# A change to a kernel

A Trainium2 kernel in raw Bass. Each change is traced through the code before it is run; then its result is given, and at the end why.

## The inputs

The reference program's inputs, by name, type and shape:

~~~text
x: float32 [16, 56, 128]
ctx_1024: float32 [16, 1500, 128]
mask_BxSxS2_if1: int32 [16, 56, 1500]
g_xattn: float32 [1]
g_ffn: float32 [1]
L0_xattn_qw: float32 [128, 128]
L0_xattn_qb: float32 [128]
L0_xattn_kw: float32 [128, 128]
L0_xattn_kb: float32 [128]
L0_xattn_vw: float32 [128, 128]
L0_xattn_vb: float32 [128]
L0_xattn_ow: float32 [128, 128]
L0_xattn_ob: float32 [128]
L0_ffn_gate_w: float32 [128, 8]
L0_ffn_bias: float32 [8]
L0_ffn_up_w: float32 [8, 128, 512]
L0_ffn_up_b: float32 [8, 512]
L0_ffn_down_w: float32 [8, 512, 128]
L0_ffn_down_b: float32 [8, 128]
L0_ffn_sw_up: float32 [128, 512]
L0_ffn_sb_up: float32 [512]
L0_ffn_sw_down: float32 [512, 128]
L0_ffn_sb_down: float32 [128]
~~~

## The kernel

This version passes the check below. Parts that the changes do not touch are left out, as marked.

~~~python
from contextlib import ExitStack
import numpy as np
import concourse.bass as bass
from concourse import mybir
ALU = mybir.AluOpType
ACT = mybir.ActivationFunctionType
F32 = mybir.dt.float32
F16 = mybir.dt.float16
I32 = mybir.dt.int32
AX = mybir.AxisListType
P = 128
B, S, D, H = 16, 56, 128, 16
DH = D // H
NK = 1500
HK = NK // 2
KT = 12
KLAST = NK - (KT - 1) * P
PAIRS = H // 2
QW = 2 * S
HQ = H * S
TOK = B * S
TT = TOK // P
MROW = 64
ONEROW = 96
QSPLIT = ONEROW - MROW
NR = S + 1
ROWS = MROW + NR
NCH = 3
CH = 512
NB = 3
VW = DH + 1
CG = 4
CW = 32
HG = 3
WIDE = CG * HG
VPAD = VW * (H - 1) + CW
BIG = 32768.0
E = 8
NE = E + 1
HID = 4 * D
HC = HID // P
EPS = 1e-5
HALF = TOK // 2
W_SCALE = 64.0
H_SCALE = 64.0
def constants():
# ... lines 47 to 57 left out
    onehot[0:NR] = np.tile(skip.astype(np.float16) * np.float16(BIG), (1, B))
    rank = np.tile(np.arange(E, 0, -1, dtype=np.float32), (P, TT))
# ... lines 60 to 66 left out
def flamingo_kernel(nc, d, out):
    with ExitStack() as ctx:
        def sb(name, shape, dt=F32):
            return ctx.enter_context(nc.sbuf_tensor(name, shape, dt))
        def sem(name):
            return ctx.enter_context(nc.semaphore(name))
        c_f32 = sb("c_f32", [P, P + 2 * P + HG])
        ident = c_f32[:, 0:P]
# ... lines 75 to 78 left out
        ones_h = sb("ones_h", [P, P], F16)
# ... lines 80 to 91 left out
        ctxT = sb("ctxT", [P, NB, NK])
        k_raw = sb("k_raw", [P, NK])
        zero = sb("zero", [P, 1])
        k_hi = sb("k_hi", [P, NK], F16)
        k_lo = sb("k_lo", [P, NK], F16)
        keys = sb("keys", [P, NB, PAIRS, NK], F16)
# ... lines 98 to 103 left out
        probs = sb("probs", [P, 3, HQ])
# ... lines 105 to 107 left out
        x_tok = sb("x_tok", [P, TT, D])
# ... lines 109 to 111 left out
        up_bias = sb("up_bias", [P, NE * HC])
        down_b = sb("down_b", [NE, D])
        down_bs = sb("down_bs", [NE, D])
        up_w = sb("up_w", [P, 2, HID])
        down_w = sb("down_w", [P, 2, HC, D])
# ... lines 117 to 120 left out
        acc = attn[:, 1, :].rearrange("p (t d) -> p t d", d=D)
# ... lines 122 to 125 left out
        topv = sb("topv", [P, 2, TT])
# ... lines 127 to 129 left out
        tmpv = sb("tmpv", [P, TT])
        route = sb("route", [P, NE, TT])
        routeT = sb("routeT", [NE, TOK])
        spent, at = keys[:, :, :, :].rearrange("p u a k -> p (u a k)"), 0
        hid = spent[:, at:at + 4 * HC * TOK].rearrange("p (v x c t) -> p v x c t", v=2, x=2, c=HC)
        at += 4 * HC * TOK
        up_p = spent[:, at:at + 4 * HID].rearrange("p (v x n) -> p v x n", v=2, x=2)
        at += 4 * HID
        down_p = spent[:, at:at + 4 * HID].rearrange("p (v x n) -> p v x n", v=2, x=2)
        at += 4 * HID
        xn_p = spent[:, at:at + 2 * TOK].rearrange("p (x t) -> p x t", x=2)
        at += 2 * TOK
        w_all = spent[:, at:at + 4 * TOK].bitcast(F32).rearrange("p (v t) -> p v t", v=2)
        hid_raw = [probs[:, c, :] for c in range(HC - 1)] + [ctxT[:, 0, 0:TOK]]
        route_dram = nc.dram_tensor("route_dram", (NE, TOK), F32, kind="Internal").ap()
        ring = ctx.enter_context(nc.psum_tensor("ring", [P, 3, 512], F32))
        st = ctx.enter_context(nc.psum_tensor("st", [P, 2, 2, 512], F32))
        pv = ctx.enter_context(nc.psum_tensor("pv", [P, 512], F32))
# ... lines 148 to 158 left out
        ffn_consts gates_tanh projected x1_done ffn_stats ffn_var ffn_ln_done xn_turned xn_copied
        gate_made score_raw score_done route_step route_done route_turned route_copied
        up_made gelu_done weighted hid_hi_done hid_lo_done down_made up_hi_split up_split down_hi_split down_split
        down_b_scaled xn_hi_done xn_split route_stored mixed mix_copied mix_turned out_step out_ready out_stored
# ... lines 163 to 166 left out
        keys_placed = [sem(f"s_keys_placed{u}") for u in range(NB)]
        up_loaded = [sem(f"s_up_loaded{u}") for u in range(2)]
        w_all_loaded = [sem(f"s_w_all_loaded{u}") for u in range(2)]
        down_loaded = [sem(f"s_down_loaded{u}") for u in range(2)]
        block = ctx.enter_context(nc.Block())
        def turn(k, u):
            return k - u + 2
        def buf(b, off):
            return (b[1] + off) % NB
        def lap(b, off):
            return b[2] + (b[1] + off) // NB
        def known(k, below):
            return isinstance(k, int) and k < below
        def has(k, off):
            return not isinstance(k, int) or 0 <= k + off < B
        def tile_keys(j):
            return P if j < KT - 1 else KLAST
        def chunk(c):
            return slice(c * CH, min((c + 1) * CH, NK))
        def width(c):
            return chunk(c).stop - c * CH
        S_STEPS, at = [], 0
# ... lines 189 to 192 left out
        SCORES = PAIRS * NCH
        K_STEPS, ANY_STEP, ATTN_STEP, V_STEPS, TURN_STEP = (0, 1, 2), 3, 4, (5, 6, 7), 11
        NORM_STEP, RECIP_STEP = 2, 4
# ... lines 196 to 322 left out
        LAG = 2
# ... lines 324 to 438 left out
        def dve_recip(dve, b):
            k, u, t = b
            dve.wait_ge(s["spread_made"], k)
            nc.vector.reciprocal(recip[:, :, :].rearrange("p r q -> p (r q)"),
                                 misc[:, 0:2 * S]).then_inc(s["recip_done"], 1)
# ... lines 444 to 483 left out
        def pool_attn(pool, b):
            k, u, t = b
            pool.wait_ge(s["recip_done"], k)
            nc.gpsimd.tensor_tensor(attn[:, :, bass.ds((k - 1) * S, S)], sums[:, :, :], recip[:, :, :],
                                    ALU.mult).then_inc(s["attn_stored"], 1)
# ... lines 489 to 499 left out
        def units(eng, unit, setup={}):
            for k in range(-2, B):
                if k in setup:
                    setup[k]()
                unit(eng, (k, k % NB, k // NB))
        mix_banks = [ring[:, 0, :], ring[:, 1, :]]
        xn_banks = [ring[:, 2, :], pv[:, :]]
        TILES = [range(0, 4), range(4, TT)]
        def sp_expert(sp, e, v):
            if e >= 2:
                sp.wait_ge(s["up_split"], e - 1)
            sp.dma_start(up_w[:, v, :], d["up_w"][bass.ds(e, 1), :, :].rearrange("e k i -> k (e i)"))\
                .then_inc(up_loaded[v], 16)
            if e >= 2:
                sp.wait_ge(s["down_split"], e - 1)
            sp.dma_start(down_w[:, v, :, :],
                         d["down_w"][bass.ds(e, 1), :, :].rearrange("e (c i) h -> i (e c) h", c=HC))\
                .then_inc(down_loaded[v], 16)
        def sp_route(sp, e, v):
            if e >= 3:
                sp.wait_ge(s["weighted"], HC * (e - 1))
            sp.dma_start(w_all[:, v, :], route_dram[e].unsqueeze(0).to_broadcast([P, TOK]))\
                .then_inc(w_all_loaded[v], 16)
        def dve_split(dve, e, v, raw, parts, loaded, used, hi_split, split):
            dve.wait_ge(loaded[v], 8 * turn(e, v))
            if not isinstance(e, int) or e >= 2:
                dve.wait_ge(used, HC * (e - 1))
            nc.vector.tensor_scalar(parts[:, v, 0, :], raw, W_SCALE, None, ALU.mult).then_inc(hi_split, 1)
            dve.wait_ge(hi_split, e + 1)
            nc.vector.scalar_tensor_tensor(out=parts[:, v, 1, :], in0=raw, scalar=W_SCALE, in1=parts[:, v, 0, :],
                                           op0=ALU.mult, op1=ALU.subtract).then_inc(split, 1)
        def dve_split_up(dve, e, v):
            dve_split(dve, e, v, up_w[:, v, :], up_p, up_loaded, s["up_made"], s["up_hi_split"], s["up_split"])
        def dve_split_down(dve, e, v):
            dve_split(dve, e, v, down_w[:, v, :, :].rearrange("p c h -> p (c h)"), down_p, down_loaded,
                      s["down_made"], s["down_hi_split"], s["down_split"])
        def pe_up(pe, e, v, c):
            if c == 0:
                pe.wait_ge(s["up_split"], e + 1)
            if not isinstance(e, int) or e >= 1 or c >= 2:
                pe.wait_ge(s["gelu_done"], HC * e + c - 1)
            for n, (w, x) in enumerate(((0, 0), (0, 1), (1, 0))):
                for h in range(2):
                    mm = nc.tensor.matmul(st[:, c % 2, h, 0:HALF], up_p[:, v, w, c * P:(c + 1) * P],
                                          xn_p[:, x, h * HALF:(h + 1) * HALF], start=(n == 0), stop=(n == 2))
            mm.then_inc(s["up_made"], 1)
        def act_gelu(act, e, v, c):
            act.wait_ge(s["up_made"], HC * e + c + 1)
            if not isinstance(e, int) or e >= 1:
                act.wait_ge(s["hid_lo_done"], HC * (e - 1) + c + 1)
            nc.scalar.activation(hid_raw[c].rearrange("p (h t) -> p h t", h=2), st[:, c % 2, :, 0:HALF],
                                 ACT.Gelu, bias=up_bias[:, bass.ds(e * HC + c, 1)],
                                 scale=1 / W_SCALE).then_inc(s["gelu_done"], 1)
        def dve_weight(dve, e, v, c):
            dve.wait_ge(s["gelu_done"], HC * e + c + 1)
            if isinstance(e, int) and e == 0:
                nc.vector.tensor_scalar(hid_raw[c], hid_raw[c], H_SCALE, None,
                                        ALU.mult).then_inc(s["weighted"], 1)
                return
            if c == 0:
                dve.wait_ge(w_all_loaded[v], 8 * (e + v))
            nc.vector.scalar_tensor_tensor(out=hid_raw[c], in0=hid_raw[c], scalar=H_SCALE,
                                           in1=w_all[:, v, :], op0=ALU.mult, op1=ALU.mult).then_inc(s["weighted"], 1)
        def dve_expert(dve, e, v):
            last = isinstance(e, int) and e == NE - 1
            for c in range(HC):
                dve_weight(dve, e, v, c)
                if c == 1 and not last:
                    dve_split_up(dve, e + 1 if isinstance(e, int) else dve.snap(e + 1), 1 - v)
                if c == 3 and not last:
                    dve_split_down(dve, e + 1 if isinstance(e, int) else dve.snap(e + 1), 1 - v)
        def act_expert(act, e, v):
            before = e - 1 if isinstance(e, int) else act.snap(e - 1)
            for c in range(HC):
                act_gelu(act, e, v, c)
                if c > 0:
                    act_hid_hi(act, e, v, c - 1)
                elif not known(e, 1):
                    act_hid_hi(act, before, 1 - v, HC - 1)
        def act_hid_hi(act, e, v, c):
            act.wait_ge(s["weighted"], HC * e + c + 1)
            if not isinstance(e, int) or e >= 2:
                act.wait_ge(s["down_made"], HC * (e - 2) + c + 1)
            nc.scalar.activation(hid[:, v, 0, c, :], hid_raw[c], ACT.Copy).then_inc(s["hid_hi_done"], 1)
        def pool_hid_lo(pool, e, v, c):
            pool.wait_ge(s["hid_hi_done"], HC * e + c + 1)
            nc.gpsimd.tensor_tensor(hid[:, v, 1, c, :], hid_raw[c], hid[:, v, 0, c, :],
                                    ALU.subtract).then_inc(s["hid_lo_done"], 1)
        def pe_down(pe, e, v, c):
            pe.wait_ge(s["hid_lo_done"], HC * e + c + 1)
            if c == 0:
                pe.wait_ge(s["down_split"], e + 1)
            for n, (w, x) in enumerate(((0, 0), (0, 1), (1, 0))):
                for h in range(2):
                    mm = nc.tensor.matmul(mix_banks[h][:, 0:HALF], down_p[:, v, w, c * P:(c + 1) * P],
                                          hid[:, v, x, c, h * HALF:(h + 1) * HALF],
                                          start=(isinstance(e, int) and e == 0 and c == 0 and n == 0), stop=False,
                                          skip_group_check=True)
            mm.then_inc(s["down_made"], 1)
        def dve_layer_norm(dve, stats, var, normed_tiles):
            for t in range(TT):
                nc.vector.bn_stats(ln_stat[:, t, :], x_tok[:, t, :]).then_inc(stats, 1)
            for t in range(TT):
                dve.wait_ge(stats, TT + t)
                nc.vector.bn_aggr(ln_mv[:, t, :], ln_stat[:, t, :]).then_inc(stats, 1)
            dve.wait_ge(stats, 2 * TT)
# ... lines 606 to 614 left out
        def _(sp):
            sp.dma_start(x_tok[:, :, :], d["x"].rearrange("b q d -> (b q) d").rearrange("(t p) d -> p t d", p=P))\
                .then_inc(s["x_loaded"], 16)
            sp_load_ctx(sp, 0, 0)
            sp_load_mask(sp, 0)
            sp.dma_start(c_rows[:, :], d["c_rows"]).then_inc(s["consts_loaded"], 16)
            sp.dma_start(ow_rows[:, :, :], d["ow"]).then_inc(s["consts_loaded"], 16)
            sp.dma_start(o_bias[:, :], d["ob"].unsqueeze(0)).then_inc(s["consts_loaded"], 16)
            sp.wait_ge(s["ones_set"], 2)
            sp.dma_start(keys[ONEROW:ONEROW + 1, :, :, :].rearrange("r u p k -> r (u p) k"),
                         ones_row[:, :].unsqueeze(1).to_broadcast([1, NB * PAIRS, NK])).then_inc(s["ones_placed"], 16)
            sp.wait_ge(s["q_split"], 1)
            sp.wait_ge(s["queries_zeroed"], 2)
            for h in range(2):
                for r in range(4):
                    sp.dma_start(queries[32 * h + r:32 * h + 32:4, :, h, :, :].rearrange("i p b q -> i p (b q)"),
                                 (q_lo if r >= 2 else q_hi)[64 * h:64 * h + 64, :]).then_inc(s["queries_placed"], 16)
            sp_load_ctx(sp, 1, 1)
            sp_load_ctx(sp, 2, 2)
            sp.dma_start(gate_w[:, :], d["gate_w"]).then_inc(s["ffn_consts"], 16)
            sp.dma_start(gate_b[:, :], d["gate_b"].unsqueeze(0).to_broadcast([P, E])).then_inc(s["ffn_consts"], 16)
            sp.dma_start(up_bias[:, :], d["up_b"]).then_inc(s["ffn_consts"], 16)
            sp.dma_start(down_b[:, :], d["down_b"]).then_inc(s["ffn_consts"], 16)
            sp.dma_start(rank[:, :], d["c_rank"]).then_inc(s["ffn_consts"], 16)
            sp_expert(sp, 0, 0)
            sp_expert(sp, 1, 1)
            units(sp, sp_unit)
            sp_expert(sp, 2, 0)
            sp.wait_ge(s["route_copied"], 2)
            sp.dma_start(route_dram[:, :], routeT[:, :]).then_inc(s["route_stored"], 16)
            sp.wait_ge(s["route_stored"], 16)
            sp_route(sp, 1, 1)
            sp_route(sp, 2, 0)
            for e in range(3, NE):
                sp_expert(sp, e, e % 2)
                sp_route(sp, e, e % 2)
            x_out = out.rearrange("b q d -> (b q) d").rearrange("(t p) d -> p t d", p=P)
            for h in range(2):
                sp.wait_ge(s["out_ready"], h + 1)
                t0, t1 = TILES[h][0], TILES[h][-1] + 1
                sp.dma_start(x_out[:, t0:t1, :], acc[:, t0:t1, :]).then_inc(s["out_stored"], 16)
            sp.wait_ge(s["out_stored"], 32)
        NFFN = 5
        NCONST = 3
        @block.scalar
        def _(act):
            nc.scalar.dma_start(w_qkv[:, :, :], d["qkv"]).then_inc(s["weights_loaded"], 16)
            nc.scalar.dma_start(c_f32[:, :], d["c_f32"]).then_inc(s["weights_loaded"], 16)
            nc.scalar.dma_start(biases[:, :], d["biases"]).then_inc(s["weights_loaded"], 16)
            nc.scalar.dma_start(ident_h[:, :], d["c_ident_h"]).then_inc(s["weights_loaded"], 16)
            nc.scalar.dma_start(queries[MROW:P, :, :, :, :].rearrange("r p h b q -> r (p h) (b q)"),
                                d["c_onehot"].unsqueeze(1).to_broadcast([P - MROW, H, TOK])).then_inc(s["onehot_loaded"], 16)
            act.wait_ge(s["ln_stats"], 2 * TT + 1)
            nc.scalar.activation(ln_rstd[:, :], ln_rstd[:, :], ACT.Sqrt).then_inc(s["ln_var"], 1)
            act.wait_ge(s["weights_loaded"], 64)
            def split_queries():
                for h in range(2):
                    w = P * len(TILES[h])
                    act.wait_ge(s["ln_turned"], h + 1)
                    nc.scalar.activation(lnT[:, 4 * P * h:4 * P * h + w], st[:, 0, h, 0:w],
                                         ACT.Copy).then_inc(s["ln_copied"], 1)
                act.wait_ge(s["q_scaled"], 1)
                nc.scalar.activation(q_hi[:, :], q_raw, ACT.Copy).then_inc(s["q_hi_done"], 1)
            units(act, act_unit, {-2: split_queries})
            act.wait_ge(s["ffn_consts"], 16 * NFFN)
            nc.scalar.activation(tanh_g[:, :], gates[:, :], ACT.Tanh).then_inc(s["gates_tanh"], 1)
            act.wait_ge(s["ffn_stats"], 2 * TT + 1)
            nc.scalar.activation(ln_rstd[:, :], ln_rstd[:, :], ACT.Sqrt).then_inc(s["ffn_var"], 1)
            for h in range(2):
                w = P * len(TILES[h])
                act.wait_ge(s["xn_turned"], h + 1)
                nc.scalar.activation(xnT[:, 4 * P * h:4 * P * h + w], xn_banks[h][:, 0:w],
                                     ACT.Copy).then_inc(s["xn_copied"], 1)
                nc.scalar.activation(xn_p[:, 0, 4 * P * h:4 * P * h + w], xn_banks[h][:, 0:w],
                                     ACT.Copy).then_inc(s["xn_hi_done"], 1)
            act.wait_ge(s["score_raw"], 1)
            nc.scalar.activation(score[:, :, :], score[:, :, :], ACT.Sigmoid).then_inc(s["score_done"], 1)
            act_expert(act, 0, 0)
            for h in range(2):
                w = P * len(TILES[h])
                act.wait_ge(s["route_turned"], h + 1)
                nc.scalar.activation(routeT[:, 4 * P * h:4 * P * h + w], xn_banks[h][0:NE, 0:w],
                                     ACT.Copy).then_inc(s["route_copied"], 1)
            act_expert(act, 1, 1)
            act_expert(act, 2, 0)
            for e in range(3, NE):
                act_expert(act, e, e % 2)
            act_hid_hi(act, NE - 1, 0, HC - 1)
            act.wait_ge(s["mixed"], 1)
            nc.scalar.activation(xnT[:, 0:HALF], mix_banks[0][:, 0:HALF], ACT.Copy,
                                 scale=1 / (W_SCALE * H_SCALE)).then_inc(s["mix_copied"], 1)
        @block.tensor
        def _(pe):
# ... lines 708 to 751 left out
            for t in range(TT):
                mm = nc.tensor.matmul(ring[:, 1, t * E:(t + 1) * E], xnT[:, t * P:(t + 1) * P], gate_w[:, :],
                                      start=True, stop=True)
            mm.then_inc(s["gate_made"], 1)
            pe.wait_ge(s["xn_split"], 2)
            for c in range(HC):
                pe_up(pe, 0, 0, c)
            pe.wait_ge(s["route_done"], 1)
            for h in range(2):
                for i, t in enumerate(TILES[h]):
                    mm = nc.tensor.transpose(xn_banks[h][0:NE, i * P:(i + 1) * P], route[:, :, t], ident)
                mm.then_inc(s["route_turned"], 1)
            for c in range(HC):
                pe_up(pe, 1, 1, c)
                pe_down(pe, 0, 0, c)
            for e in range(2, NE):
                for c in range(HC):
                    pe_up(pe, e, e % 2, c)
                    pe_down(pe, e - 1, (e - 1) % 2, c)
            for c in range(HC):
                pe_down(pe, NE - 1, 0, c)
            pe.wait_ge(s["route_copied"], 2)
            pe.wait_ge(s["down_b_scaled"], 1)
            for h in range(2):
                nc.tensor.matmul(mix_banks[h][:, 0:HALF], down_bs[:, :], routeT[:, h * HALF:(h + 1) * HALF],
                                 start=False, stop=True, skip_group_check=True).then_inc(s["mixed"], 1)
            for h in range(2):
                pe.wait_ge(s["mix_copied"], 2)
                for i, t in enumerate(TILES[h]):
                    mm = nc.tensor.transpose(st[:, 0, h, i * P:(i + 1) * P], xnT[:, t * P:(t + 1) * P], ident)
                mm.then_inc(s["mix_turned"], 1)
        @block.vector
        def _(dve):
            nc.vector.memset(ones_row[:, :], 1.0).then_inc(s["ones_set"], 1)
            nc.vector.memset(ones_h[:, :], 1.0).then_inc(s["ones_set"], 1)
            dve.wait_ge(s["x_loaded"], 16)
            dve_layer_norm(dve, s["ln_stats"], s["ln_var"], s["ln_done"])
# ... lines 789 to 800 left out
            nc.vector.tensor_tensor(ow_rows[0:1, 0, :], pv[0:1, 0:D], o_bias[:, :],
                                    ALU.add).then_inc(s["bias_added"], 1)
            units(dve, dve_unit)
            dve_norm(dve, (B, B % NB, B // NB))
            dve_recip(dve, (B, B % NB, B // NB))
            for e in range(2):
                dve_split_up(dve, e, e)
                dve_split_down(dve, e, e)
            dve.wait_ge(s["gates_tanh"], 1)
            for h in range(2):
                t0, t1 = TILES[h][0], TILES[h][-1] + 1
                dve.wait_ge(s["projected"], h + 1)
                nc.vector.scalar_tensor_tensor(out=x_tok[:, t0:t1, :].rearrange("p t d -> p (t d)"),
                                               in0=mix_banks[h][:, 0:(t1 - t0) * P], scalar=tanh_g[:, 0:1],
# ... lines 815 to 818 left out
            for h in range(2):
                cols = slice(4 * P * h, 4 * P * h + P * len(TILES[h]))
                dve.wait_ge(s["xn_hi_done"], h + 1)
                nc.vector.tensor_tensor(xn_p[:, 1, cols], xn_banks[h][:, 0:P * len(TILES[h])], xn_p[:, 0, cols],
                                        ALU.subtract).then_inc(s["xn_split"], 1)
            nc.vector.tensor_scalar(down_bs[:, :], down_b[:, :], W_SCALE * H_SCALE, None,
                                    ALU.mult).then_inc(s["down_b_scaled"], 1)
            dve.wait_ge(s["gate_made"], 1)
            nc.vector.tensor_tensor(score[:, :, :], ring[:, 1, 0:TT * E].rearrange("p (t e) -> p t e", e=E),
                                    gate_b[:, :].unsqueeze(1).to_broadcast([P, TT, E]),
                                    ALU.add).then_inc(s["score_raw"], 1)
            dve.wait_ge(s["score_done"], 1)
            steps = [0]
            def then(op):
                op.then_inc(s["route_step"], 1)
                steps[0] += 1
                dve.wait_ge(s["route_step"], steps[0])
            def over_experts(v):
                return v.unsqueeze(2).to_broadcast([P, TT, E])
            rank3 = rank[:, :].rearrange("p (t e) -> p t e", e=E)
            then(nc.vector.memset(route[:, 0, :], 1.0))
            for r, chosen in enumerate((pick1, pick2)):
# ... lines 841 to 845 left out
                dve_weight(dve, 0, 0, r)
# ... lines 847 to 852 left out
            for r, chosen in enumerate((pick1, pick2)):
                then(nc.vector.tensor_tensor(topv[:, r, :], topv[:, r, :], tmpv[:, :], ALU.mult))
                then(nc.vector.tensor_tensor(chosen[:, :, :], chosen[:, :, :], over_experts(topv[:, r, :]), ALU.mult))
            nc.vector.tensor_tensor(route[:, 1:NE, :].rearrange("p e t -> p t e"), pick1[:, :, :], pick2[:, :, :],
                                    ALU.add).then_inc(s["route_done"], 1)
            for c in (2, 3):
                dve_weight(dve, 0, 0, c)
            for e in range(1, NE):
                dve_expert(dve, e, e % 2)
            dve.wait_ge(s["mixed"], 2)
            nc.vector.tensor_scalar(xnT[:, HALF:TOK], mix_banks[1][:, 0:HALF], 1 / (W_SCALE * H_SCALE), None,
                                    ALU.mult).then_inc(s["mix_copied"], 1)
            for h in range(2):
                t0, t1 = TILES[h][0], TILES[h][-1] + 1
                dve.wait_ge(s["mix_turned"], h + 1)
                op = nc.vector.tensor_reduce(tmpv[:, t0:t1],
                                             st[:, 0, h, 0:(t1 - t0) * P].rearrange("p (t d) -> p t d", d=D), AX.X,
                                             ALU.max, apply_absolute_value=True)
            op.then_inc(s["out_step"], 1)
            dve.wait_ge(s["out_step"], 1)
            nc.vector.tensor_scalar(tmpv[:, :], tmpv[:, :], 0.1, 1e-6, ALU.mult, ALU.add).then_inc(s["out_step"], 1)
            dve.wait_ge(s["out_step"], 2)
            nc.vector.reciprocal(tmpv[:, :], tmpv[:, :]).then_inc(s["out_step"], 1)
            dve.wait_ge(s["out_step"], 3)
            nc.vector.tensor_scalar(tmpv[:, :], tmpv[:, :], tanh_g[:, 1:2], 0.1, ALU.mult,
                                    ALU.mult).then_inc(s["out_step"], 1)
            dve.wait_ge(s["out_step"], 4)
            for h in range(2):
                for i, t in enumerate(TILES[h]):
                    op = nc.vector.scalar_tensor_tensor(out=acc[:, t, :], in0=st[:, 0, h, i * P:(i + 1) * P],
                                                        scalar=tmpv[:, t:t + 1], in1=x_tok[:, t, :],
                                                        op0=ALU.mult, op1=ALU.add)
                op.then_inc(s["out_ready"], 1)
        @block.gpsimd
        def _(pool):
            nc.gpsimd.memset(zero[:, :], 0.0).then_inc(s["queries_zeroed"], 1)
            pool.wait_ge(s["queries_zeroed"], 1)
            nc.gpsimd.memset(queries[0:MROW, :, :, :, :], 0.0).then_inc(s["queries_zeroed"], 1)
            units(pool, pool_unit)
            pool_attn(pool, (B, B % NB, B // NB))
            for c in range(HC):
                pool_hid_lo(pool, 0, 0, c)
            for e in range(1, NE):
                for c in range(HC):
                    pool_hid_lo(pool, e, e % 2, c)
_INS = {
    "x": "x", "ob": "L0_xattn_ob", "gate_w": "L0_ffn_gate_w", "gate_b": "L0_ffn_bias",
}
def kernel(**inputs):
# ... lines 902 to 936 left out
    for k, a in arrays.items():
        feeds["in_" + k] = a
        aps[k] = nc.dram_tensor("in_" + k, a.shape, mybir.dt.from_np(a.dtype), kind="ExternalInput").ap()
    out = nc.dram_tensor("out_0", (B, S, D), F32, kind="ExternalOutput").ap()
# ... lines 941 to 944 left out
~~~

## The check

Each version is built for the chip and then run in the instruction-level simulator with its race detector on. The run must end, and the outputs must be finite and agree with the reference within bounds. A version can fail by a data race, a semaphore race, a deadlock, NaN or inf, wrong values, a read of memory that it has not written, or a refusal by the build. The simulator fills memory that was never written with NaN and refuses most reads of bytes that still belong to an earlier tile.

## Change 1, to the kernel above

~~~diff
--- before.py
+++ after.py
@@ -42,7 +42,9 @@
 EPS = 1e-5
 HALF = TOK // 2
 W_SCALE = 64.0
-H_SCALE = 64.0
+TILES = [range(0, 4), range(4, TT)]
+HR = 6
+EARLY = 4
 def constants():
     row = np.arange(P)
     group, lane = row // CW, row % CW
@@ -110,8 +112,6 @@
         gate_w = sb("gate_w", [P, E])
         gate_b = sb("gate_b", [P, E])
         up_bias = sb("up_bias", [P, NE * HC])
-        down_b = sb("down_b", [NE, D])
-        down_bs = sb("down_bs", [NE, D])
         up_w = sb("up_w", [P, 2, HID])
         down_w = sb("down_w", [P, 2, HC, D])
         ln_stat = sb("ln_stat", [P, TT, 6])
@@ -129,19 +129,15 @@
         tmp = sb("tmp", [P, TT, E])
         tmpv = sb("tmpv", [P, TT])
         route = sb("route", [P, NE, TT])
-        routeT = sb("routeT", [NE, TOK])
-        spent, at = keys[:, :, :, :].rearrange("p u a k -> p (u a k)"), 0
-        hid = spent[:, at:at + 4 * HC * TOK].rearrange("p (v x c t) -> p v x c t", v=2, x=2, c=HC)
-        at += 4 * HC * TOK
-        up_p = spent[:, at:at + 4 * HID].rearrange("p (v x n) -> p v x n", v=2, x=2)
-        at += 4 * HID
-        down_p = spent[:, at:at + 4 * HID].rearrange("p (v x n) -> p v x n", v=2, x=2)
-        at += 4 * HID
-        xn_p = spent[:, at:at + 2 * TOK].rearrange("p (x t) -> p x t", x=2)
-        at += 2 * TOK
-        w_all = spent[:, at:at + 4 * TOK].bitcast(F32).rearrange("p (v t) -> p v t", v=2)
-        hid_raw = [probs[:, c, :] for c in range(HC - 1)] + [ctxT[:, 0, 0:TOK]]
-        route_dram = nc.dram_tensor("route_dram", (NE, TOK), F32, kind="Internal").ap()
+        spent = [keys[:, u, :, :].rearrange("p a k -> p (a k)") for u in range(NB)]
+        hid = spent[0][:, 0:HR * 2 * TOK].rearrange("p (v x t) -> p v x t", v=HR, x=2)
+        HELD = 5
+        split_w = [spent[1 + e // HELD][:, 4 * HID * (e % HELD):4 * HID * (e % HELD + 1)]
+                   .rearrange("p (m x n) -> p m x n", m=2, x=2) for e in range(NE)]
+        xn_p = spent[2][:, 4 * HID * (NE - HELD):4 * HID * (NE - HELD) + 2 * TOK].rearrange("p (x t) -> p x t", x=2)
+        down_b = k_raw[0:1, 0:NE * D]
+        bias_p, bias_lo = k_hi[0:2, 0:NE * D], k_lo[0:1, 0:NE * D]
+        hid_raw = [probs[:, i, :] for i in range(3)]
         ring = ctx.enter_context(nc.psum_tensor("ring", [P, 3, 512], F32))
         st = ctx.enter_context(nc.psum_tensor("st", [P, 2, 2, 512], F32))
         pv = ctx.enter_context(nc.psum_tensor("pv", [P, 512], F32))
@@ -156,17 +152,17 @@
         k_made k_raw_stored k_hi_made k_lo_made v_made v_stored
         scored max_read max_merged max_turned max_copied
         st_made exps_done pv_done masked pv_read sums_done spread_made recip_done attn_stored
-        ffn_consts gates_tanh projected x1_done ffn_stats ffn_var ffn_ln_done xn_turned xn_copied
-        gate_made score_raw score_done route_step route_done route_turned route_copied
-        up_made gelu_done weighted hid_hi_done hid_lo_done down_made up_hi_split up_split down_hi_split down_split
-        down_b_scaled xn_hi_done xn_split route_stored mixed mix_copied mix_turned out_step out_ready out_stored
+        ffn_consts bias_loaded bias_scaled bias_hi_done bias_lo_done bias_moved
+        gates_tanh projected x1_done ffn_stats ffn_var ffn_ln_done xn_turned xn_copied
+        gate_made score_raw score_done route_step route_done
+        up_made gelu_done hid_hi_done hid_lo_done down_made combined up_hi_split up_split down_hi_split down_split
+        xn_hi_done xn_split out_step out_ready out_stored
         """.split()
         s = {n: sem("s_" + n) for n in names}
         ctx_loaded = [sem(f"s_ctx_loaded{u}") for u in range(NB)]
         mask_placed = [sem(f"s_mask_placed{u}") for u in range(NB)]
         keys_placed = [sem(f"s_keys_placed{u}") for u in range(NB)]
         up_loaded = [sem(f"s_up_loaded{u}") for u in range(2)]
-        w_all_loaded = [sem(f"s_w_all_loaded{u}") for u in range(2)]
         down_loaded = [sem(f"s_down_loaded{u}") for u in range(2)]
         block = ctx.enter_context(nc.Block())
         def turn(k, u):
@@ -504,98 +500,100 @@
                 unit(eng, (k, k % NB, k // NB))
         mix_banks = [ring[:, 0, :], ring[:, 1, :]]
         xn_banks = [ring[:, 2, :], pv[:, :]]
-        TILES = [range(0, 4), range(4, TT)]
-        def sp_expert(sp, e, v):
+        down_banks = [mix_banks, xn_banks]
+        def sp_expert(sp, e):
+            v = e % 2
             if e >= 2:
                 sp.wait_ge(s["up_split"], e - 1)
-            sp.dma_start(up_w[:, v, :], d["up_w"][bass.ds(e, 1), :, :].rearrange("e k i -> k (e i)"))\
-                .then_inc(up_loaded[v], 16)
+            sp.dma_start(up_w[:, v, :], d["up_w"][e, :, :]).then_inc(up_loaded[v], 16)
             if e >= 2:
                 sp.wait_ge(s["down_split"], e - 1)
-            sp.dma_start(down_w[:, v, :, :],
-                         d["down_w"][bass.ds(e, 1), :, :].rearrange("e (c i) h -> i (e c) h", c=HC))\
+            sp.dma_start(down_w[:, v, :, :], d["down_w"][e, :, :].rearrange("(c i) h -> i c h", c=HC))\
                 .then_inc(down_loaded[v], 16)
-        def sp_route(sp, e, v):
-            if e >= 3:
-                sp.wait_ge(s["weighted"], HC * (e - 1))
-            sp.dma_start(w_all[:, v, :], route_dram[e].unsqueeze(0).to_broadcast([P, TOK]))\
-                .then_inc(w_all_loaded[v], 16)
-        def dve_split(dve, e, v, raw, parts, loaded, used, hi_split, split):
-            dve.wait_ge(loaded[v], 8 * turn(e, v))
-            if not isinstance(e, int) or e >= 2:
-                dve.wait_ge(used, HC * (e - 1))
-            nc.vector.tensor_scalar(parts[:, v, 0, :], raw, W_SCALE, None, ALU.mult).then_inc(hi_split, 1)
-            dve.wait_ge(hi_split, e + 1)
-            nc.vector.scalar_tensor_tensor(out=parts[:, v, 1, :], in0=raw, scalar=W_SCALE, in1=parts[:, v, 0, :],
-                                           op0=ALU.mult, op1=ALU.subtract).then_inc(split, 1)
-        def dve_split_up(dve, e, v):
-            dve_split(dve, e, v, up_w[:, v, :], up_p, up_loaded, s["up_made"], s["up_hi_split"], s["up_split"])
-        def dve_split_down(dve, e, v):
-            dve_split(dve, e, v, down_w[:, v, :, :].rearrange("p c h -> p (c h)"), down_p, down_loaded,
-                      s["down_made"], s["down_hi_split"], s["down_split"])
-        def pe_up(pe, e, v, c):
+        def dve_split(dve, e):
+            up, down = up_w[:, e % 2, :], down_w[:, e % 2, :, :].rearrange("p c h -> p (c h)")
+            if e == 0:
+                dve.wait_ge(s["st_made"], KT * (B - 2))
+            if e == HELD:
+                dve.wait_ge(s["st_made"], KT * (B - 1))
+            dve.wait_ge(up_loaded[e % 2], 16 * (e // 2 + 1))
+            nc.vector.tensor_scalar(split_w[e][:, 0, 0, :], up, W_SCALE, None, ALU.mult).then_inc(s["up_hi_split"], 1)
+            dve.wait_ge(down_loaded[e % 2], 16 * (e // 2 + 1))
+            nc.vector.tensor_scalar(split_w[e][:, 1, 0, :], down, W_SCALE, None,
+                                    ALU.mult).then_inc(s["down_hi_split"], 1)
+            dve.wait_ge(s["up_hi_split"], e + 1)
+            nc.vector.scalar_tensor_tensor(out=split_w[e][:, 0, 1, :], in0=up, scalar=W_SCALE,
+                                           in1=split_w[e][:, 0, 0, :], op0=ALU.mult,
+                                           op1=ALU.subtract).then_inc(s["up_split"], 1)
+            dve.wait_ge(s["down_hi_split"], e + 1)
+            nc.vector.scalar_tensor_tensor(out=split_w[e][:, 1, 1, :], in0=down, scalar=W_SCALE,
+                                           in1=split_w[e][:, 1, 0, :], op0=ALU.mult,
+                                           op1=ALU.subtract).then_inc(s["down_split"], 1)
+        def dve_bias(dve):
+            dve.wait_ge(s["bias_loaded"], 16)
+            nc.vector.tensor_scalar(down_b, down_b, W_SCALE, None, ALU.mult).then_inc(s["bias_scaled"], 1)
+            dve.wait_ge(s["bias_scaled"], 1)
+            dve.wait_ge(keys_placed[(B - 1) % NB], 64 * ((B - 1) // NB + 1))
+            nc.vector.tensor_copy(bias_p[0:1, :], down_b).then_inc(s["bias_hi_done"], 1)
+            dve.wait_ge(s["bias_hi_done"], 1)
+            nc.vector.tensor_tensor(bias_lo, down_b, bias_p[0:1, :], ALU.subtract).then_inc(s["bias_lo_done"], 1)
+        def pe_up(pe, n):
+            e, c = divmod(n, HC)
             if c == 0:
                 pe.wait_ge(s["up_split"], e + 1)
-            if not isinstance(e, int) or e >= 1 or c >= 2:
-                pe.wait_ge(s["gelu_done"], HC * e + c - 1)
-            for n, (w, x) in enumerate(((0, 0), (0, 1), (1, 0))):
+            if n >= 2:
+                pe.wait_ge(s["gelu_done"], n - 1)
+            for i, (w, x) in enumerate(((0, 0), (0, 1), (1, 0))):
                 for h in range(2):
-                    mm = nc.tensor.matmul(st[:, c % 2, h, 0:HALF], up_p[:, v, w, c * P:(c + 1) * P],
-                                          xn_p[:, x, h * HALF:(h + 1) * HALF], start=(n == 0), stop=(n == 2))
+                    cols = P * len(TILES[h])
+                    mm = nc.tensor.matmul(st[:, n % 2, h, 0:cols], split_w[e][:, 0, w, c * P:(c + 1) * P],
+                                          xn_p[:, x, 4 * P * h:4 * P * h + cols], start=(i == 0), stop=(i == 2))
             mm.then_inc(s["up_made"], 1)
-        def act_gelu(act, e, v, c):
-            act.wait_ge(s["up_made"], HC * e + c + 1)
-            if not isinstance(e, int) or e >= 1:
-                act.wait_ge(s["hid_lo_done"], HC * (e - 1) + c + 1)
-            nc.scalar.activation(hid_raw[c].rearrange("p (h t) -> p h t", h=2), st[:, c % 2, :, 0:HALF],
-                                 ACT.Gelu, bias=up_bias[:, bass.ds(e * HC + c, 1)],
-                                 scale=1 / W_SCALE).then_inc(s["gelu_done"], 1)
-        def dve_weight(dve, e, v, c):
-            dve.wait_ge(s["gelu_done"], HC * e + c + 1)
-            if isinstance(e, int) and e == 0:
-                nc.vector.tensor_scalar(hid_raw[c], hid_raw[c], H_SCALE, None,
-                                        ALU.mult).then_inc(s["weighted"], 1)
-                return
-            if c == 0:
-                dve.wait_ge(w_all_loaded[v], 8 * (e + v))
-            nc.vector.scalar_tensor_tensor(out=hid_raw[c], in0=hid_raw[c], scalar=H_SCALE,
-                                           in1=w_all[:, v, :], op0=ALU.mult, op1=ALU.mult).then_inc(s["weighted"], 1)
-        def dve_expert(dve, e, v):
-            last = isinstance(e, int) and e == NE - 1
-            for c in range(HC):
-                dve_weight(dve, e, v, c)
-                if c == 1 and not last:
-                    dve_split_up(dve, e + 1 if isinstance(e, int) else dve.snap(e + 1), 1 - v)
-                if c == 3 and not last:
-                    dve_split_down(dve, e + 1 if isinstance(e, int) else dve.snap(e + 1), 1 - v)
-        def act_expert(act, e, v):
-            before = e - 1 if isinstance(e, int) else act.snap(e - 1)
-            for c in range(HC):
-                act_gelu(act, e, v, c)
-                if c > 0:
-                    act_hid_hi(act, e, v, c - 1)
-                elif not known(e, 1):
-                    act_hid_hi(act, before, 1 - v, HC - 1)
-        def act_hid_hi(act, e, v, c):
-            act.wait_ge(s["weighted"], HC * e + c + 1)
-            if not isinstance(e, int) or e >= 2:
-                act.wait_ge(s["down_made"], HC * (e - 2) + c + 1)
-            nc.scalar.activation(hid[:, v, 0, c, :], hid_raw[c], ACT.Copy).then_inc(s["hid_hi_done"], 1)
-        def pool_hid_lo(pool, e, v, c):
-            pool.wait_ge(s["hid_hi_done"], HC * e + c + 1)
-            nc.gpsimd.tensor_tensor(hid[:, v, 1, c, :], hid_raw[c], hid[:, v, 0, c, :],
+        def act_gelu(act, n):
+            act.wait_ge(s["up_made"], n + 1)
+            if n >= 3:
+                act.wait_ge(s["hid_lo_done"], n - 2)
+            nc.scalar.activation(hid_raw[n % 3], st[:, n % 2, :, :].rearrange("p h t -> p (h t)")[:, 0:TOK], ACT.Gelu,
+                                 bias=up_bias[:, n:n + 1], scale=1 / W_SCALE).then_inc(s["gelu_done"], 1)
+        def act_hid_hi(act, n):
+            act.wait_ge(s["gelu_done"], n + 1)
+            if n >= HR:
+                act.wait_ge(s["down_made"], n - HR + 1)
+            nc.scalar.activation(hid[:, n % HR, 0, :], hid_raw[n % 3], ACT.Copy).then_inc(s["hid_hi_done"], 1)
+        def dve_hid_lo(dve, n):
+            dve.wait_ge(s["hid_hi_done"], n + 1)
+            nc.vector.tensor_tensor(hid[:, n % HR, 1, :], hid_raw[n % 3], hid[:, n % HR, 0, :],
                                     ALU.subtract).then_inc(s["hid_lo_done"], 1)
-        def pe_down(pe, e, v, c):
-            pe.wait_ge(s["hid_lo_done"], HC * e + c + 1)
+        def pe_down(pe, n):
+            e, c = divmod(n, HC)
+            pe.wait_ge(s["hid_lo_done"], n + 1)
             if c == 0:
                 pe.wait_ge(s["down_split"], e + 1)
-            for n, (w, x) in enumerate(((0, 0), (0, 1), (1, 0))):
-                for h in range(2):
-                    mm = nc.tensor.matmul(mix_banks[h][:, 0:HALF], down_p[:, v, w, c * P:(c + 1) * P],
-                                          hid[:, v, x, c, h * HALF:(h + 1) * HALF],
-                                          start=(isinstance(e, int) and e == 0 and c == 0 and n == 0), stop=False,
-                                          skip_group_check=True)
+                if e >= 2:
+                    pe.wait_ge(s["combined"], e - 1)
+                for t in range(TT):
+                    nc.tensor.matmul(down_banks[e % 2][t // 4][:, P * (t % 4):P * (t % 4 + 1)], ones_h[0:2, :],
+                                     bias_p[:, D * e:D * (e + 1)], start=(t % 4 == 0), stop=False,
+                                     skip_group_check=True)
+            for t in range(TT):
+                for x, w in ((0, 0), (0, 1), (1, 0)):
+                    mm = nc.tensor.matmul(down_banks[e % 2][t // 4][:, P * (t % 4):P * (t % 4 + 1)],
+                                          hid[:, n % HR, x, P * t:P * (t + 1)], split_w[e][:, 1, w, c * P:(c + 1) * P],
+                                          start=False, stop=(c == HC - 1 and x == 1), skip_group_check=True)
             mm.then_inc(s["down_made"], 1)
+        def dve_combine(dve, e):
+            dve.wait_ge(s["down_made"], HC * (e + 1))
+            if e:
+                dve.wait_ge(s["combined"], e)
+            for h in range(2):
+                if e == 0:
+                    op = nc.vector.tensor_scalar(acc[:, TILES[h][0]:TILES[h][-1] + 1, :].rearrange("p t d -> p (t d)"),
+                                                 down_banks[0][h][:, 0:P * len(TILES[h])], 1 / W_SCALE, None, ALU.mult)
+                for i, t in enumerate(TILES[h] if e else ()):
+                    op = nc.vector.scalar_tensor_tensor(out=acc[:, t, :], in0=down_banks[e % 2][h][:, P * i:P * (i + 1)],
+                                                        scalar=route[:, e, t:t + 1], in1=acc[:, t, :],
+                                                        op0=ALU.mult, op1=ALU.add)
+            op.then_inc(s["combined"], 1)
         def dve_layer_norm(dve, stats, var, normed_tiles):
             for t in range(TT):
                 nc.vector.bn_stats(ln_stat[:, t, :], x_tok[:, t, :]).then_inc(stats, 1)
@@ -634,27 +632,23 @@
             sp.dma_start(gate_w[:, :], d["gate_w"]).then_inc(s["ffn_consts"], 16)
             sp.dma_start(gate_b[:, :], d["gate_b"].unsqueeze(0).to_broadcast([P, E])).then_inc(s["ffn_consts"], 16)
             sp.dma_start(up_bias[:, :], d["up_b"]).then_inc(s["ffn_consts"], 16)
-            sp.dma_start(down_b[:, :], d["down_b"]).then_inc(s["ffn_consts"], 16)
             sp.dma_start(rank[:, :], d["c_rank"]).then_inc(s["ffn_consts"], 16)
-            sp_expert(sp, 0, 0)
-            sp_expert(sp, 1, 1)
+            for e in range(2):
+                sp_expert(sp, e)
             units(sp, sp_unit)
-            sp_expert(sp, 2, 0)
-            sp.wait_ge(s["route_copied"], 2)
-            sp.dma_start(route_dram[:, :], routeT[:, :]).then_inc(s["route_stored"], 16)
-            sp.wait_ge(s["route_stored"], 16)
-            sp_route(sp, 1, 1)
-            sp_route(sp, 2, 0)
-            for e in range(3, NE):
-                sp_expert(sp, e, e % 2)
-                sp_route(sp, e, e % 2)
+            sp.wait_ge(s["k_lo_made"], NCH * B)
+            sp.dma_start(down_b, d["down_b"].rearrange("e h -> (e h)").unsqueeze(0)).then_inc(s["bias_loaded"], 16)
+            sp.wait_ge(s["bias_lo_done"], 1)
+            sp.dma_start(bias_p[1:2, :], bias_lo).then_inc(s["bias_moved"], 16)
+            for e in range(2, NE):
+                sp_expert(sp, e)
             x_out = out.rearrange("b q d -> (b q) d").rearrange("(t p) d -> p t d", p=P)
             for h in range(2):
                 sp.wait_ge(s["out_ready"], h + 1)
                 t0, t1 = TILES[h][0], TILES[h][-1] + 1
-                sp.dma_start(x_out[:, t0:t1, :], acc[:, t0:t1, :]).then_inc(s["out_stored"], 16)
+                sp.dma_start(x_out[:, t0:t1, :], x_tok[:, t0:t1, :]).then_inc(s["out_stored"], 16)
             sp.wait_ge(s["out_stored"], 32)
-        NFFN = 5
+        NFFN = 4
         NCONST = 3
         @block.scalar
         def _(act):
@@ -689,20 +683,9 @@
                                      ACT.Copy).then_inc(s["xn_hi_done"], 1)
             act.wait_ge(s["score_raw"], 1)
             nc.scalar.activation(score[:, :, :], score[:, :, :], ACT.Sigmoid).then_inc(s["score_done"], 1)
-            act_expert(act, 0, 0)
-            for h in range(2):
-                w = P * len(TILES[h])
-                act.wait_ge(s["route_turned"], h + 1)
-                nc.scalar.activation(routeT[:, 4 * P * h:4 * P * h + w], xn_banks[h][0:NE, 0:w],
-                                     ACT.Copy).then_inc(s["route_copied"], 1)
-            act_expert(act, 1, 1)
-            act_expert(act, 2, 0)
-            for e in range(3, NE):
-                act_expert(act, e, e % 2)
-            act_hid_hi(act, NE - 1, 0, HC - 1)
-            act.wait_ge(s["mixed"], 1)
-            nc.scalar.activation(xnT[:, 0:HALF], mix_banks[0][:, 0:HALF], ACT.Copy,
-                                 scale=1 / (W_SCALE * H_SCALE)).then_inc(s["mix_copied"], 1)
+            for n in range(NE * HC):
+                act_gelu(act, n)
+                act_hid_hi(act, n)
         @block.tensor
         def _(pe):
             pe.wait_ge(s["weights_loaded"], 64)
@@ -754,32 +737,13 @@
                                       start=True, stop=True)
             mm.then_inc(s["gate_made"], 1)
             pe.wait_ge(s["xn_split"], 2)
-            for c in range(HC):
-                pe_up(pe, 0, 0, c)
-            pe.wait_ge(s["route_done"], 1)
-            for h in range(2):
-                for i, t in enumerate(TILES[h]):
-                    mm = nc.tensor.transpose(xn_banks[h][0:NE, i * P:(i + 1) * P], route[:, :, t], ident)
-                mm.then_inc(s["route_turned"], 1)
-            for c in range(HC):
-                pe_up(pe, 1, 1, c)
-                pe_down(pe, 0, 0, c)
-            for e in range(2, NE):
-                for c in range(HC):
-                    pe_up(pe, e, e % 2, c)
-                    pe_down(pe, e - 1, (e - 1) % 2, c)
-            for c in range(HC):
-                pe_down(pe, NE - 1, 0, c)
-            pe.wait_ge(s["route_copied"], 2)
-            pe.wait_ge(s["down_b_scaled"], 1)
-            for h in range(2):
-                nc.tensor.matmul(mix_banks[h][:, 0:HALF], down_bs[:, :], routeT[:, h * HALF:(h + 1) * HALF],
-                                 start=False, stop=True, skip_group_check=True).then_inc(s["mixed"], 1)
-            for h in range(2):
-                pe.wait_ge(s["mix_copied"], 2)
-                for i, t in enumerate(TILES[h]):
-                    mm = nc.tensor.transpose(st[:, 0, h, i * P:(i + 1) * P], xnT[:, t * P:(t + 1) * P], ident)
-                mm.then_inc(s["mix_turned"], 1)
+            pe.wait_ge(s["bias_moved"], 16)
+            pe.wait_ge(s["score_raw"], 1)
+            for n in range(NE * HC + 2):
+                if n < NE * HC:
+                    pe_up(pe, n)
+                if n >= 2:
+                    pe_down(pe, n - 2)
         @block.vector
         def _(dve):
             nc.vector.memset(ones_row[:, :], 1.0).then_inc(s["ones_set"], 1)
@@ -801,11 +765,11 @@
             nc.vector.tensor_tensor(ow_rows[0:1, 0, :], pv[0:1, 0:D], o_bias[:, :],
                                     ALU.add).then_inc(s["bias_added"], 1)
             units(dve, dve_unit)
+            dve_bias(dve)
+            for e in range(EARLY):
+                dve_split(dve, e)
             dve_norm(dve, (B, B % NB, B // NB))
             dve_recip(dve, (B, B % NB, B // NB))
-            for e in range(2):
-                dve_split_up(dve, e, e)
-                dve_split_down(dve, e, e)
             dve.wait_ge(s["gates_tanh"], 1)
             for h in range(2):
                 t0, t1 = TILES[h][0], TILES[h][-1] + 1
@@ -821,8 +785,6 @@
                 dve.wait_ge(s["xn_hi_done"], h + 1)
                 nc.vector.tensor_tensor(xn_p[:, 1, cols], xn_banks[h][:, 0:P * len(TILES[h])], xn_p[:, 0, cols],
                                         ALU.subtract).then_inc(s["xn_split"], 1)
-            nc.vector.tensor_scalar(down_bs[:, :], down_b[:, :], W_SCALE * H_SCALE, None,
-                                    ALU.mult).then_inc(s["down_b_scaled"], 1)
             dve.wait_ge(s["gate_made"], 1)
             nc.vector.tensor_tensor(score[:, :, :], ring[:, 1, 0:TT * E].rearrange("p (t e) -> p t e", e=E),
                                     gate_b[:, :].unsqueeze(1).to_broadcast([P, TT, E]),
@@ -836,39 +798,39 @@
             def over_experts(v):
                 return v.unsqueeze(2).to_broadcast([P, TT, E])
             rank3 = rank[:, :].rearrange("p (t e) -> p t e", e=E)
-            then(nc.vector.memset(route[:, 0, :], 1.0))
             for r, chosen in enumerate((pick1, pick2)):
                 then(nc.vector.tensor_reduce(topv[:, r, :], score[:, :, :], AX.X, ALU.max))
                 then(nc.vector.tensor_tensor(tmp[:, :, :], score[:, :, :], over_experts(topv[:, r, :]), ALU.is_equal))
                 then(nc.vector.tensor_tensor(tmp[:, :, :], tmp[:, :, :], rank3, ALU.mult))
                 then(nc.vector.tensor_reduce(tmpv[:, :], tmp[:, :, :], AX.X, ALU.max))
                 then(nc.vector.tensor_tensor(chosen[:, :, :], tmp[:, :, :], over_experts(tmpv[:, :]), ALU.is_equal))
-                dve_weight(dve, 0, 0, r)
+                dve_hid_lo(dve, r)
                 if r == 0:
                     then(nc.vector.scalar_tensor_tensor(out=score[:, :, :], in0=chosen[:, :, :], scalar=-4.0,
                                                         in1=score[:, :, :], op0=ALU.mult, op1=ALU.add))
             then(nc.vector.scalar_tensor_tensor(out=tmpv[:, :], in0=topv[:, 0, :], scalar=1e-6, in1=topv[:, 1, :],
                                                 op0=ALU.add, op1=ALU.add))
             then(nc.vector.reciprocal(tmpv[:, :], tmpv[:, :]))
+            dve_hid_lo(dve, 2)
             for r, chosen in enumerate((pick1, pick2)):
-                then(nc.vector.tensor_tensor(topv[:, r, :], topv[:, r, :], tmpv[:, :], ALU.mult))
+                then(nc.vector.scalar_tensor_tensor(out=topv[:, r, :], in0=topv[:, r, :], scalar=1 / W_SCALE,
+                                                    in1=tmpv[:, :], op0=ALU.mult, op1=ALU.mult))
                 then(nc.vector.tensor_tensor(chosen[:, :, :], chosen[:, :, :], over_experts(topv[:, r, :]), ALU.mult))
             nc.vector.tensor_tensor(route[:, 1:NE, :].rearrange("p e t -> p t e"), pick1[:, :, :], pick2[:, :, :],
                                     ALU.add).then_inc(s["route_done"], 1)
-            for c in (2, 3):
-                dve_weight(dve, 0, 0, c)
-            for e in range(1, NE):
-                dve_expert(dve, e, e % 2)
-            dve.wait_ge(s["mixed"], 2)
-            nc.vector.tensor_scalar(xnT[:, HALF:TOK], mix_banks[1][:, 0:HALF], 1 / (W_SCALE * H_SCALE), None,
-                                    ALU.mult).then_inc(s["mix_copied"], 1)
-            for h in range(2):
-                t0, t1 = TILES[h][0], TILES[h][-1] + 1
-                dve.wait_ge(s["mix_turned"], h + 1)
-                op = nc.vector.tensor_reduce(tmpv[:, t0:t1],
-                                             st[:, 0, h, 0:(t1 - t0) * P].rearrange("p (t d) -> p t d", d=D), AX.X,
-                                             ALU.max, apply_absolute_value=True)
-            op.then_inc(s["out_step"], 1)
+            for n in range(3, NE * HC):
+                dve_hid_lo(dve, n)
+                e, c = divmod(n, HC)
+                if c == 1 and EARLY + e < NE:
+                    dve_split(dve, EARLY + e)
+                if c == 2 and e:
+                    if e == 1:
+                        dve.wait_ge(s["route_done"], 1)
+                    dve_combine(dve, e - 1)
+            dve_combine(dve, NE - 1)
+            dve.wait_ge(s["combined"], NE)
+            nc.vector.tensor_reduce(tmpv[:, :], acc[:, :, :], AX.X, ALU.max,
+                                    apply_absolute_value=True).then_inc(s["out_step"], 1)
             dve.wait_ge(s["out_step"], 1)
             nc.vector.tensor_scalar(tmpv[:, :], tmpv[:, :], 0.1, 1e-6, ALU.mult, ALU.add).then_inc(s["out_step"], 1)
             dve.wait_ge(s["out_step"], 2)
@@ -878,8 +840,8 @@
                                     ALU.mult).then_inc(s["out_step"], 1)
             dve.wait_ge(s["out_step"], 4)
             for h in range(2):
-                for i, t in enumerate(TILES[h]):
-                    op = nc.vector.scalar_tensor_tensor(out=acc[:, t, :], in0=st[:, 0, h, i * P:(i + 1) * P],
+                for t in TILES[h]:
+                    op = nc.vector.scalar_tensor_tensor(out=x_tok[:, t, :], in0=acc[:, t, :],
                                                         scalar=tmpv[:, t:t + 1], in1=x_tok[:, t, :],
                                                         op0=ALU.mult, op1=ALU.add)
                 op.then_inc(s["out_ready"], 1)
@@ -890,11 +852,6 @@
             nc.gpsimd.memset(queries[0:MROW, :, :, :, :], 0.0).then_inc(s["queries_zeroed"], 1)
             units(pool, pool_unit)
             pool_attn(pool, (B, B % NB, B // NB))
-            for c in range(HC):
-                pool_hid_lo(pool, 0, 0, c)
-            for e in range(1, NE):
-                for c in range(HC):
-                    pool_hid_lo(pool, e, e % 2, c)
 _INS = {
     "x": "x", "ob": "L0_xattn_ob", "gate_w": "L0_ffn_gate_w", "gate_b": "L0_ffn_bias",
 }
~~~

### Trace

1. The hunks, in order.
- Constants: `H_SCALE` goes; `TILES`, `HR = 6` and `EARLY = 4` arrive.
- SBUF: `down_b`, `down_bs`, `routeT` and `w_all` go, and so does the DRAM tensor `route_dram`. `hid` moves to `keys` slot 0, `split_w` to slots 1 and 2, `xn_p` to slot 2, and the bias rows to `k_raw`, `k_hi` and `k_lo`.
- Semaphores: the `bias_*` names and `combined` arrive; `weighted`, the `route_*` copies and the `mix*` names go.
- Helpers: the up, gelu, hi, lo and down functions are rewritten on a flat `n = 4e + c`, the split function on e alone, and `dve_combine` is new.
- SP: bias loads replace the route stores, and the output is stored from `x_tok`.
- ACT: one loop over 36 values of n. PE: up(n), then down(n-2).
- DVE: bias and early splits go before `dve_norm`; the lo parts, late splits and combines are in one loop. Pool loses `pool_hid_lo`.

2. Sizes. One keys slot holds 8*1500 = 12000 fp16 per partition. `hid` takes 6*2*896 = 10752; five experts take 5*2048 = 10240; slot 2 takes 4*2048 + 1792 = 9984. The bias takes 1152 of 1500. All fit, and the removed buffers only free space.

3. Is slot 1 still read when `dve_split(dve, 0)` writes it? Slot 1 serves batches 1, 4, 7, 10 and 13. The wait is `KT * (B - 2)` = 168, which is 14 batches of 12 steps, so batch 13 is included. Slot 2's last batch is 14, and e = 5 waits for 180. The increments of `st_made` are in left-out lines (pe_scores_t); the counts agree if each step adds one.

4. Bias path. SP waits `k_lo_made` for 48, loads `down_b`, and raises `bias_loaded` to 16. DVE scales, waits `bias_scaled`, waits `keys_placed[0]` for 64*6 = 384 (batch 15 is the sixth use of slot 0), and writes `bias_p[0:1]` and then `bias_lo`. SP then moves `bias_lo` to row 1, and PE waits `bias_moved` for 16. Who increments `k_lo_made` and `keys_placed` is left out. The printed order has no cycle: SP waits for DVE's bias only after loading it.

5. PSUM. The banks of `down_banks[0]` held projections and gate scores. PE waits `score_raw` for 1, so the DVE read of `ring[:, 1, ...]` is over. `down_banks[1]` is `ring[:, 2]` and `pv`; `pe.wait_ge(s["xn_split"], 2)` covers DVE's reads, and DVE itself waited for `xn_hi_done`, after ACT's copies.

6. Accumulation. The bias matmul has `start=(t % 4 == 0)`, so it clears the bank once. The PSUM page of the Trainium skill says such a matmul clears the written bits over the whole 2 KiB bank in the quadrants written. Tiles 1 to 3 then overwrite and the later hid matmuls add. The last of each tile is x = 1 at c = 3, where `stop` holds. Expert e reuses the banks of e-2 after `combined` reaches e-1, which closes the reuse.

7. The ring of `hid` and `hid_raw`. At n = 6 ACT waits `down_made` for 1, so slot 0 is free; DVE's lo part follows `hid_hi_done` 7 and inherits that. `act_gelu` at n = 3 waits `hid_lo_done` for 1, so `probs[:, 0, :]` is free. `pe_up` at n = 2 waits `gelu_done` for 1, which frees `st[:, 0]`.

8. Combine order. At n = 6 DVE calls `dve_combine(dve, 0)`, which waits `down_made` for 4. PE issues down(3) in its trip 5, before up(6), so the wait can be met as far as the combine goes. Scale: PSUM carries 64 times the value; expert 0 takes `1 / W_SCALE`, and `topv` carries `1 / W_SCALE` for the others.

9. Which experts does DVE split? Before the loop: `for e in range(EARLY): dve_split(dve, e)`, so 0, 1, 2 and 3. In the loop: `for n in range(3, NE * HC)` with `if c == 1 and EARLY + e < NE: dve_split(dve, EARLY + e)`. Trips by hand: n = 3 is (0, 3), no split; n = 4 is (1, 0), no split; n = 5 is (1, 1), split 5; n = 9 splits 6; n = 13 splits 7; n = 17 splits 8. Expert 4 needs e = 0, c = 1, which is n = 1.

10. Does another line split expert 4? n = 0, 1 and 2 are handled inside routing by `dve_hid_lo(dve, r)` and `dve_hid_lo(dve, 2)`; neither has a split beside it. The diff prints the whole routing block. Left-out lines are unchanged, so they cannot be making this call with the new two-argument signature, which also rules out dve_unit and dve_layer_norm. Expert 4 is therefore never split.

11. Consequence at n = 5, with counts. After the early splits, `up_hi_split`, `up_split`, `down_hi_split` and `down_split` are each 4. SP: `sp_expert(4)` waits `up_split` for 3 and `sp_expert(5)` for 4, so both load. DVE in `dve_split(dve, 5)` passes `up_loaded[1]` at 16*3 = 48 (experts 1, 3 and 5), and writes the two hi parts, bringing `up_hi_split` and `down_hi_split` to 5. Next is `dve.wait_ge(s["up_hi_split"], e + 1)`, which is 6. Only DVE increments that semaphore, and DVE is the engine waiting. The wait never ends.

12. Is n = 5 reached, or does something stop earlier? hid_lo(3), (4) and (5) need gelu(5), which needs up(5) and hence `up_split` for 2, already 4. gelu(5) needs `hid_lo_done` for 3, given in routing. DVE reaches the split, then stops. PE can go no further than up(8): down(6), which follows it in the same trip, needs `hid_lo_done` 7, and that needs hid_lo(6), never issued. SP waits at `sp_expert(6)` on `up_split` for 5. Every engine with work left is stuck.

13. Other places. `dve_hid_lo` on DVE reads SBUF only, all from partition 0. `x_tok` is updated elementwise and stored after `out_ready`. No fault appears there.

14. Weighing. The missing split of expert 4 is certain on every schedule and leaves DVE waiting for a sixth `up_hi_split` that only it could give. No earlier race, bad read or bank conflict was found in the printed lines. The forecast is a deadlock in the expert loop at n = 5.

Verdict before the run: it deadlocks (chance of passing: 3 in 100).

### Result

The version deadlocked.

~~~text
DeadlockException: Deadlock detected!
simulate(): machine quiescent with 43 timeline(s) still parked — deadlock:
  core 0 I-1318: parked on SemWait { wait: SyncWait { sync_type: semaphore, id: 167, ant_name: Some("s_up_made"), wait_mode: sem_ge_imm, wait_value: Some(10), wait_reg: None }, receive_overhead_ns: 4 }
  core 0 I-331: parked on SemWait { wait: SyncWait { sync_type: semaphore, id: 174, ant_name: Some("s_up_split"), wait_mode: sem_ge_imm, wait_value: Some(5), wait_reg: None }, receive_overhead_ns: 0 }
  core 0 I-6686: parked on SemWait { wait: SyncWait { sync_type: semaphore, id: 170, ant_name: Some("s_hid_lo_done"), wait_mode: sem_ge_imm, wait_value: Some(7), wait_reg: None }, receive_overhead_ns: 29 }
~~~

## Trying a fix

Steps 9 to 11 found this fault: expert 4 is never split. Three waits of 43 are printed: SP's `s_up_split` 5 in `sp_expert(6)`, ACT's `s_up_made` 10 in gelu(9), PE's `s_hid_lo_done` 7 in down(6). The late splits must start at `EARLY`.

~~~diff
--- before.py
+++ after.py
@@ -822,6 +822,6 @@
                 dve_hid_lo(dve, n)
                 e, c = divmod(n, HC)
-                if c == 1 and EARLY + e < NE:
-                    dve_split(dve, EARLY + e)
+                if c == 1 and EARLY + e - 1 < NE:
+                    dve_split(dve, EARLY + e - 1)
                 if c == 2 and e:
                     if e == 1:
~~~

The loop now splits 4 to 8 at n = 5, 9, 13, 17 and 21, so `up_hi_split` reaches each `e + 1`. PE first needs these experts at up(16), up(20), up(24), up(28) and up(32), all later. SP loads each after the split two experts before. No space is added. The remaining risk is a race or wrong value in the expert loop's later part, which the deadlock kept from running. Chance of passing: 87 in 100.

The patched version passed the check.

It was not run on a chip. The patch cures the fault: expert 4 is now split before expert 5, so each wait for `e + 1` in `dve_split` can be met. It gives up one thing: experts 5 to 8 are each split four trips later than the change wrote. A call `dve_split(dve, EARLY)` beside the routing's `dve_hid_lo` calls would mend it too; no run tested that.

## Why change 1 failed

The rule that decides the case comes from the code: a wait for `e + 1` on a count that gains one per expert needs every lower expert split first. Before the change, experts 0 and 1 were split ahead and `dve_expert` split `e + 1` from e = 1, so no index was missing. A chip would hang too (not run): the Trainium skill's page on debugging hangs names unsatisfiable semaphore waits as a cause.

The trace in hindsight. Steps 9 and 11 decided it, and they hold: step 9 ran the loop and found that expert 4 needs n = 1, and step 11 turned that into a wait that DVE cannot meet. Step 12 foretold where PE and SP stop, and the message agrees. DVE's own wait is not among the three printed; it follows from the code. Steps 3 and 4 rested on left-out increments of `st_made`, `k_lo_made` and `keys_placed`; the patched version keeps those waits and passes, which settles them for the simulator only. No second fault showed.

To carry over. When a change moves some trips of a loop ahead of it and starts the rest from an offset, list the indices handled by both parts and check that the set has no gap, above all where waits count to `e + 1`.
